# A change to a kernel

A Trainium2 kernel in Tile. Each change is traced through the code before it is run; then its result is given, and at the end why.

## The kernel

This version passes the check below. Parts that the changes do not touch are left out, as marked.

~~~python
from contextlib import ExitStack
import concourse.bass as bass
import concourse.tile as tile
from concourse import mybir
from concourse.masks import make_identity
from concourse._compat import with_exitstack
F32 = mybir.dt.float32
U32 = mybir.dt.uint32
AF = mybir.ActivationFunctionType
ALU = mybir.AluOpType
AX = mybir.AxisListType
PSUM = bass.MemoryType.PSUM
DRAM = bass.MemoryType.DRAM
P = 128
T = 256
Q = 128
NS = T // Q
C = 256
DI = 512
# ... lines 20 to 25 stand in the diff
N2 = 64
TAPS = 4
DTK = 32
NE = 8
FF = 1024
KF = FF // P
ROW = C + 1
@with_exitstack
def tile_conv_attn_hybrid(ctx: ExitStack, tc: tile.TileContext, a: dict, out: bass.AP, cap: int, st: int):
    nc = tc.nc
    mm = nc.tensor.matmul
    act = nc.scalar.activation
    tt = nc.vector.tensor_tensor
    ts = nc.vector.tensor_scalar
    x = a["x"]
    NB, _, L = x.shape
# ... lines 42 to 44 left out
    names = iter(range(10**9))
    def nm(s):
        return f"{s}_{next(names)}"
    const = ctx.enter_context(tc.tile_pool(name="const", bufs=1))
    dram1 = ctx.enter_context(tc.tile_pool(name="dram1", bufs=1, space=DRAM))
    t2_d = dram1.tile([NB, C, L], F32, name="t2_d")
    buf_d = dram1.tile([NSLOT, ROW], F32, name="buf_d")
    ans_d = dram1.tile([NSLOT + 1, C], F32, name="ans_d")
    ident = const.tile([P, P], F32, name="ident")
    make_identity(nc, ident)
    dest_all = const.tile([P, NT // P], U32, name="dest_all")
    def column(value):
        t = const.tile([P, 1], F32, name=nm("col"), tag=nm("col"))
        nc.vector.memset(t, value)
        return t
    one_c = column(1.0)
    eps5_c = column(1e-5)
    EPS = 1.1920928955078125e-07
    epsb_c = column(EPS * 1e-5)
    def mixers(es):
# ... lines 65 to 71 stand in the diff
            src = a[name]
            t = wp.tile(list(src.shape), F32, name=f"w_{name}", tag=f"w_{name}")
            eng.dma_start(t, src)
# ... lines 75 to 89 stand in the diff
        ln_g = load("ln_g")
        ln_b = load("ln_b")
        m_in = load("m_in_w")
        m_cw = load("m_conv_w")
        m_cb = load("m_conv_b")
        m_xp = load("m_xproj_w")
        m_dtw = load("m_dt_w")
        dt_one = load("dt_one")
        neg_a0 = load("m_Alog")
        m_d = load("m_D")
        m_out = load("m_out_w")
        w_out = load("w_out")
        act(neg_a0, neg_a0, AF.Exp)
        ts(neg_a0, neg_a0, -1.0, None, ALU.mult)
        s_in = load("W_in", nc.scalar)
# ... lines 105 to 109 left out
        neg_a1 = load("A_log", nc.scalar)
# ... lines 111 to 126 left out
        mean_c = filled(1.0 / C, [P, P], "mean_c")
        mean_d = filled(1.0 / DI, [P, P], "mean_d")
        ones = filled(1.0, [P, P], "ones")
        def mask(name, base, cm, step):
            t = wp.tile([P, P], F32, name=name, tag=name)
            nc.gpsimd.affine_select(
                out=t, in_=ones, pattern=[[step, P]], compare_op=ALU.is_ge, fill=0.0, base=base, channel_multiplier=cm
# ... lines 134 to 136 left out
        before = mask("before", -1, -1, 1)
        after = mask("after", -1, 1, -1)
        def diagonal(scales, name):
            rows, n = scales.shape
            t = wp.tile([rows, n, rows], F32, name=name, tag=name)
            for i in range(n):
                nc.gpsimd.tensor_scalar(t[:, i], ident[:rows, :rows], scales[:, i : i + 1], None, ALU.mult)
            return t
        diag_d0 = diagonal(m_d, "diag_d0")
        diag_m = diagonal(m_cw.rearrange("p j k -> p (j k)"), "diag_m")
# ... lines 147 to 161 stand in the diff
                    pt_s[:, k * C : (k + 1) * C],
                    w_nat[:, m, k * P : (k + 1) * P],
                    w_gate[:, m],
                    start=m == 0,
                    stop=m == KC - 1,
                )
        nc.scalar.copy(w_gate, pt_s.rearrange("p (k g) -> p k g", k=KC))
        w_cen = wp.tile([P, KC, C], F32, name="w_cen", tag="w_cen")
        w_mean = wp.tile([P, KC], F32, name="w_mean", tag="w_mean")
        for k in range(KC):
            nc.vector.tensor_reduce(w_mean[:, k : k + 1], w_in[:, k], AX.X, ALU.add)
        ts(w_mean, w_mean, -1.0 / C, None, ALU.mult)
        for k in range(KC):
            ts(w_cen[:, k], w_in[:, k], w_mean[:, k : k + 1], None, ALU.add)
        w_res = w_in
        for k in range(KC):
# ... lines 178 to 184 stand in the diff
        nc.scalar.copy(m_inb, pt_s[:, : 2 * KD])
        for k in range(KC):
            ts(m_in[:, k], m_in[:, k], ln_g[:, k : k + 1], None, ALU.mult)
        rank = wp.tile([P, NE], F32, name="rank", tag="rank")
        nc.gpsimd.iota(rank, pattern=[[-1, NE]], base=NE, channel_multiplier=0, allow_small_or_imprecise_dtypes=True)
        base_slot = wp.tile([P, NE], F32, name="base_slot", tag="base_slot")
        nc.gpsimd.iota(
            base_slot, pattern=[[cap, NE]], base=0, channel_multiplier=0, allow_small_or_imprecise_dtypes=True
        )
        seen = wp.tile([P, NE], F32, name="seen", tag="seen")
        nc.gpsimd.memset(seen, 0.0)
        zrow = 1
        zeros = wp.tile([P, zrow * ROW], F32, name="zeros", tag="zeros")
        nc.gpsimd.memset(zeros, 0.0)
        def clear_rows():
            for r in range(0, NSLOT, P * zrow):
                k = min(zrow, (NSLOT - r) // P)
                nc.scalar.dma_start(
                    buf_d[r : r + P * k, :].rearrange("(p k) w -> p (k w)", p=P), zeros[:, : k * ROW]
                )
            nc.scalar.dma_start(ans_d[NSLOT : NSLOT + 1, :], zeros[0:1, :C])
        SETS = "natural_log_exp_and_others"
        nc.scalar.preload_act_table_set(SETS)
        def silus(*tiles):
            for t in tiles:
                tc.keep_in_program_order(act(t, t, AF.Silu))
            return tc.keep_in_program_order(nc.scalar.preload_act_table_set(SETS))
# ... lines 212 to 231 stand in the diff
            if first:
                nc.gpsimd.memset(raw[:, :, : TAPS - 1], 0.0)
            else:
                nc.gpsimd.tensor_copy(raw[:, :, : TAPS - 1], carry[tag])
        def keep(raw, tag):
# ... lines 237 to 279 stand in the diff
                        for k in range(KC):
# ... lines 281 to 291 stand in the diff
                        mm(pi[:, m], diag_m[:, j * TAPS + k], raw[:, j, k : k + T], start=k == 0, stop=k == TAPS - 1)
# ... lines 293 to 317 stand in the diff
                act(e[:, mp * 2 : mp * 2 + 2], pp, AF.Abs)
# ... lines 319 to 434 stand in the diff
            k_.res = res = work([P, KC, T], "res1", 2)
            tt(res, xc, over_channels(rstd), ALU.mult)
            tt(res, res, x1, ALU.add)
            yield
            raw = work([P, KD, TAPS - 1 + T], "raw1")
            rbc = work([P, 1, TAPS - 1 + T], "rbc")
# ... lines 441 to 463 stand in the diff
                        pd[:, s * NH : (s + 1) * NH],
                        xn[:, k, s * Q : (s + 1) * Q],
                        s_in[:, k, o : o + NH],
                        start=k == 0,
                        stop=k == KC - 1,
# ... lines 469 to 507 stand in the diff
            bcs, dt, da = k_.bcs, k_.dt1, k_.da1
            hh = NH // 2
            cc = work([P, T], "cc")
            for g in range(2):
                nc.sync.dma_start(cc[g * N2 : (g + 1) * N2], bcs[N2:])
            halves = [slice(g * N2, (g + 1) * N2) for g in range(2)]
            if k_.c == 0:
                state = work([P, hh, HD], "state", 2)
                nc.gpsimd.memset(state, 0.0)
                carry["state"] = state
# ... lines 518 to 560 stand in the diff
                    px.rearrange("p (h d) -> p h d", h=NH),
                    dt[:, s, :, None].to_broadcast([P, NH, HD]),
# ... lines 563 to 569 stand in the diff
                    mm(po[:, j], diag_d1[:, j], xs[:, j, sl], start=j == 0, stop=False, skip_group_check=True)
                for h in range(NH):
                    mm(half(h), xdt[:, h], decay[:, h], start=False, stop=False, skip_group_check=True)
                for h in range(NH):
# ... lines 574 to 581 stand in the diff
                tt(new, state, dend[:, NH:, None].to_broadcast([P, hh, HD]), ALU.mult)
                tt(new, new, ph, ALU.add)
                carry["state"] = new
                yield
# ... lines 586 to 595 stand in the diff
            t2 = work([P, KC, T], "t2")
            tt(t2, po, over_channels(rr), ALU.mult)
# ... lines 598 to 608 stand in the diff
                        pl[:, s * NE : (s + 1) * NE],
                        xc[:, k, s * Q : (s + 1) * Q],
                        g_w[:, k],
# ... lines 612 to 624 stand in the diff
                return t[:, :, None].to_broadcast([P, NS, NE])
            def along(t):
# ... lines 627 to 637 stand in the diff
            nc.vector.tensor_reduce(top, ex, AX.X, ALU.max)
            nc.vector.tensor_copy(row[:, :, C], top)
            hot = small("hot")
            tt(hot, ex, per(top), ALU.is_equal)
# ... lines 642 to 648 stand in the diff
                mm(o, ones, seen, start=False, stop=s == 0)
                for s2 in range(s):
# ... lines 651 to 656 stand in the diff
            nc.vector.tensor_reduce(slot, hot, AX.X, ALU.add)
            ts(kept, pos, float(cap), None, ALU.is_lt)
            tt(slot, slot, pos, ALU.add)
            ts(slot, slot, float(-NSLOT), None, ALU.add)
            tt(slot, slot, kept, ALU.mult)
            ts(slot, slot, float(NSLOT), None, ALU.add)
            i0 = (b * L + c * T) // P
            nc.vector.tensor_copy(dest_all[:, i0 : i0 + NS], slot)
            for s in range(NS):
                nc.gpsimd.indirect_dma_start(
                    out=buf_d,
                    out_offset=bass.IndirectOffsetOnAxis(ap=dest_all[:, i0 + s : i0 + s + 1], axis=0),
                    in_=row[:, s],
# ... lines 670 to 673 left out
            yield
        def then(*gens):
            for g in gens:
                yield from g
        chunks = []
        for b in range(NB):
            for c in range(NCH):
# ... lines 681 to 721 stand in the diff
        pt_p = es.enter_context(tc.tile_pool(name="pt", bufs=2, space=PSUM))
        ph_p = es.enter_context(tc.tile_pool(name="ph", bufs=4, space=PSUM))
        po_p = es.enter_context(tc.tile_pool(name="po", bufs=2, space=PSUM))
        cp = es.enter_context(tc.tile_pool(name="expert_const", bufs=1))
        one_row = cp.tile([1, P], F32, name="one_row")
        nc.vector.memset(one_row, 1.0)
        zero = cp.tile([P, C], F32, name="zero")
        nc.vector.memset(zero, 0.0)
        nj = st // P
        for e in range(NE):
            w1 = wp.tile([P, KC, FF], F32, name=nm("w1"), tag="w1")
            nc.sync.dma_start(w1, a["w1"][e].rearrange("(k p) f -> p k f", p=P))
            w2 = wp.tile([P, KF, C], F32, name=nm("w2"), tag="w2")
            nc.sync.dma_start(w2, a["w2"][e].rearrange("(k p) d -> p k d", p=P))
            b1 = wp.tile([P, KF], F32, name=nm("b1"), tag="b1")
            nc.sync.dma_start(b1, a["b1"][e])
            b2 = wp.tile([1, C], F32, name=nm("b2"), tag="b2")
            nc.sync.dma_start(b2, a["b2"][e : e + 1])
            for r in range(e * cap, (e + 1) * cap, st):
                rows = wk.tile([P, nj, ROW], F32, name=nm("rows"), tag="rows", bufs=3)
                nc.sync.dma_start(rows, buf_d[r : r + st].rearrange("(j p) w -> p j w", p=P))
# ... lines 743 to 749 left out
                for f in range(KF):
                    ph = ph_p.tile([P, st], F32, name=nm("ph"), tag="ph")
# ... lines 752 to 760 left out
                for j in range(nj):
                    po = po_p.tile([P, C], F32, name=nm("po"), tag="po")
# ... lines 763 to 772 left out
    def combine(es):
        wk = es.enter_context(tc.tile_pool(name="out_work", bufs=3))
        pt_p = es.enter_context(tc.tile_pool(name="out_ps", bufs=6, space=PSUM))
        W = 512
        nj = W // P
        for b in range(NB):
            for c in range(L // W):
                sl = slice(c * W, (c + 1) * W)
                t2 = wk.tile([P, KC, W], F32, name=nm("t2o"), tag="t2o")
                nc.sync.dma_start(t2, t2_d[b].rearrange("(k p) l -> p k l", p=P)[:, :, sl])
                rows = wk.tile([P, nj, C], F32, name=nm("ansrows"), tag="ansrows")
# ... lines 784 to 800 left out
def layouts(i):
    import numpy as np
    def blocks(w):
        w = np.asarray(w)
        return w.reshape(-1, P, w.shape[1]).transpose(1, 0, 2)
    def cols(v):
        return np.asarray(v).reshape(-1, P).T
    def wide(w):
        pad = np.zeros((w.shape[0], DTK - DTR), w.dtype)
# ... lines 810 to 812 left out
    l0 = {k[8:]: np.asarray(v) for k, v in i.items() if k.startswith("L0_conv_")}
    at = {k[8:]: np.asarray(v) for k, v in i.items() if k.startswith("L1_attn_")}
    ff = {k[7:]: np.asarray(v) for k, v in i.items() if k.startswith("L1_ffn_")}
    x = np.asarray(i["x"])
    arrays = {
        "x": x.reshape(x.shape[0], x.shape[1], -1),
        "w_in": blocks(l0["w_in"].T),
        "w_gate": blocks(l0["w_gate"].T),
        "b_gate": cols(l0["b_gate"]),
        "ln_g": cols(l0["ln_g"]),
        "ln_b": cols(l0["ln_b"]),
        "m_in_w": blocks(l0["m_in_w"].T),
        "m_conv_w": blocks(l0["m_conv_w"]),
        "m_conv_b": cols(l0["m_conv_b"]),
# ... lines 827 to 833 stand in the diff
        "W_in": blocks(at["W_in"].T),
        "conv_w": blocks(at["conv_w"][:DI]),
        "conv_b": cols(at["conv_b"][:DI]),
        "conv_w_bc": at["conv_w"][DI:],
        "conv_b_bc": at["conv_b"][DI:][:, None],
        "dt_bias": spread(at["dt_bias"]),
        "A_log": spread(at["A_log"]),
        "Dp": cols(np.repeat(at["Dp"], HD)),
        "gnorm_w": cols(at["gnorm_w"]),
        "norm_w": cols(at["norm_w"]),
        "W_out": blocks(at["W_out"].T),
        "gate_w": blocks(ff["gate_w"]),
        "gate_b": spread(ff["gate_b"]),
        "w1": ff["w1"],
        "b1": ff["b1"].reshape(NE, KF, P).transpose(0, 2, 1),
# ... lines 849 to 852 left out
def kernel(**inputs):
# ... lines 854 to 857 left out
    nb, _, hh, ww = inputs["x"].shape
# ... lines 859 to 871 left out
~~~

## The check

Each version is built for the chip and then run in the instruction-level simulator with its race detector on. The run must end, and the outputs must be finite and agree with the reference within bounds. A version can fail by a data race, a semaphore race, a deadlock, NaN or inf, wrong values, a read of memory that it has not written, or a refusal by the build. The simulator fills memory that was never written with NaN and refuses most reads of bytes that still belong to an earlier tile. Tile gives a tile its slot at its first write; tiles of one tag take their slots in the order in which the code first writes them, while other ready work may be reordered; a deadlock over slots is found when the kernel is built.

## Change 1, to the kernel above

~~~diff
--- before.py
+++ after.py
@@ -20,6 +20,9 @@
 KC = C // P
 KD = DI // P
 NST = 16
+SQ = 4
+R = P // SQ
+NG = DI // R
 DTR = 16
 NH = 8
 HD = 64
@@ -65,7 +68,7 @@
         wp = es.enter_context(tc.tile_pool(name="weights", bufs=1))
         dram2 = es.enter_context(tc.tile_pool(name="dram2", bufs=3, space=DRAM))
         wk = es.enter_context(tc.tile_pool(name="work", bufs=1))
-        pw = es.enter_context(tc.tile_pool(name="pw", bufs=4, space=PSUM))
+        pw = es.enter_context(tc.tile_pool(name="pw", bufs=1, space=PSUM))
         pu = es.enter_context(tc.tile_pool(name="pu", bufs=1, space=PSUM))
         py_p = es.enter_context(tc.tile_pool(name="py", bufs=1, space=PSUM))
         def load(name, eng=nc.sync):
@@ -75,15 +78,18 @@
             return t
         def work(shape, tag, bufs=1):
             return wk.tile(shape, F32, name=nm(tag), tag=tag, bufs=bufs)
-        def bank():
-            return pw.tile([P, 512], F32, name=nm("bank"), tag="w")
+        def bank_a():
+            return pw.tile([P, 512], F32, name=nm("bank_a"), tag="a", bufs=2)
+        def bank_b():
+            return pw.tile([P, 512], F32, name=nm("bank_b"), tag="b", bufs=1)
+        def bank_c():
+            return pw.tile([P, 512], F32, name=nm("bank_c"), tag="c", bufs=2)
         def two(t):
             return t.rearrange("p (m l) -> p m l", m=2)
-        def load_x(b, c):
-            xin = work([P, KC, T], "xin", 3)
-            nc.sync.dma_start(xin, x[b].rearrange("(k p) l -> p k l", p=P)[:, :, c * T : (c + 1) * T])
+        def load_x(k_, tag):
+            xin = work([P, KC, T], tag)
+            nc.sync.dma_start(xin, x[k_.b].rearrange("(k p) l -> p k l", p=P)[:, :, k_.c * T : (k_.c + 1) * T])
             return xin
-        first_x = load_x(0, 0)
         w_in = load("w_in")
         w_gate = load("w_gate")
         b_gate = load("b_gate")
@@ -147,15 +153,15 @@
         diag_d1 = diagonal(s_d, "diag_d1")
         diag_x = diagonal(s_cw.rearrange("p j k -> p (j k)"), "diag_x")
         diag_bc = diagonal(s_cwbc, "diag_bc")
-        pt_s = pw.tile([P, 512], F32, name="setup_t", tag="w")
-        w_nat = wk.tile([P, KC, C], F32, name="w_nat", tag="sq", bufs=1)
+        pt_s = bank_a()
+        w_nat = wk.tile([P, KC, C], F32, name="w_nat", tag="sq", bufs=2)
         for m in range(KC):
             for k in range(KC):
                 nc.tensor.transpose(
                     pt_s[:, (m * KC + k) * P : (m * KC + k + 1) * P], w_in[:, k, m * P : (m + 1) * P], ident
                 )
         nc.scalar.copy(w_nat, pt_s.rearrange("p (m l) -> p m l", m=KC))
-        pt_s = pw.tile([P, 512], F32, name="setup_g", tag="w")
+        pt_s = bank_a()
         for k in range(KC):
             for m in range(KC):
                 mm(
@@ -178,7 +184,7 @@
             blk = w_res[:, k, k * P : (k + 1) * P]
             tt(blk, blk, ident, ALU.add)
         m_inb = wp.tile([P, 2 * KD], F32, name="m_inb", tag="m_inb")
-        pt_s = pw.tile([P, 512], F32, name="setup_b", tag="w")
+        pt_s = bank_a()
         for o in range(2 * KD):
             for k in range(KC):
                 mm(pt_s[:, o : o + 1], m_in[:, k, o * P : (o + 1) * P], ln_b[:, k : k + 1], start=k == 0, stop=k == KC - 1)
@@ -212,20 +218,20 @@
         def inv_sqrt(dst, src, eps, scale=1.0):
             act(dst, src, AF.Ln, bias=eps, scale=scale)
             act(dst, dst, AF.Exp, scale=-0.5)
-        def mean_square(src, mean, nk):
-            sq = work([P, nk, T], "sq") if nk == KC else big()
+        def mean_square(src, mean, sq, bank):
+            nk = sq.shape[1]
             act(sq, src, AF.Square)
             pv = bank()
             for k in range(nk):
                 mm(pv[:, :T], mean, sq[:, k], start=k == 0, stop=k == nk - 1)
             return pv[:, :T]
-        def centred(src):
+        def centred(src, tag, bank):
             pm = bank()
             for k in range(KC):
                 mm(pm[:, :T], mean_c, src[:, k], start=k == 0, stop=k == KC - 1)
-            xc = work([P, KC, T], "xc")
+            xc = work([P, KC, T], f"xc{tag}")
             tt(xc, src, pm[:, None, :T].to_broadcast([P, KC, T]), ALU.subtract)
-            return xc, mean_square(xc, mean_c, KC)
+            return xc, mean_square(xc, mean_c, work([P, KC, T], "sq", 2), bank)
         def over_channels(t):
             return t[:, None, :].to_broadcast([P, KC, T])
         def halo(raw, tag, first):
@@ -237,43 +243,37 @@
             tail = work([raw.shape[0], raw.shape[1], TAPS - 1], f"tail_{tag}", 2)
             nc.gpsimd.tensor_copy(tail, raw[:, :, T:])
             carry[tag] = tail
-        def big(pattern="p (j l) -> p j l", **dims):
-            return work([P, KD * T], "big", 4).rearrange(pattern, **(dims or {"l": T}))
+        def scratch(shape, tag):
+            return dram2.tile(shape, F32, name=nm(tag), tag=tag)
         carry = {}
-        da_bufs = []
-        for i in range(2):
-            t = wp.tile([P, KD, T], F32, name=f"da{i}", tag=f"da{i}")
-            nc.gpsimd.memset(t[:, :, 0:1], 0.0)
-            da_bufs.append(t)
-        da_turn = [0]
         class Chunk:
             pass
         def front0(k_):
             first = k_.c == 0
-            xin = k_.xin
-            pc = two(bank())
+            xin = load_x(k_, "xin")
+            yield
+            pc = two(bank_a())
             for m in range(KC):
                 for k in range(KC):
                     mm(pc[:, m], w_cen[:, k, m * P : (m + 1) * P], xin[:, k], start=k == 0, stop=k == KC - 1)
-            pv = mean_square(pc, mean_c, KC)
-            k_.pre0 = pre0 = work([P, KC + 2 * KD, T], "pre0", 2)
-            pg = two(bank())
+            pv = mean_square(pc, mean_c, work([P, KC, T], "sq", 2), bank_a)
+            yield
+            rstd = work([P, T], "rstd", 3)
+            inv_sqrt(rstd, pv, eps5_c)
+            t = work([P, KC, T], "t")
+            tt(t, pc, over_channels(rstd), ALU.mult)
+            yield
+            k_.pre0 = pre0 = work([P, KC + 2 * KD, T], "pre0")
+            pg = two(bank_a())
             for m in range(KC):
                 for k in range(KC):
                     mm(pg[:, m], w_gate[:, k, m * P : (m + 1) * P], xin[:, k], start=k == 0, stop=k == KC - 1)
-            yield
-            rstd = work([P, T], "rstd")
-            inv_sqrt(rstd, pv, eps5_c)
-            t = work([P, KC, T], "t")
-            tt(t, pc, over_channels(rstd), ALU.mult)
-            for k in range(KC):
-                act(pre0[:, k], pg[:, k], AF.Identity, bias=b_gate[:, k : k + 1])
-            yield
+                act(pre0[:, m], pg[:, m], AF.Identity, bias=b_gate[:, m : m + 1])
             raw = work([P, KD, TAPS - 1 + T], "raw0")
             halo(raw, "raw0", first)
             for half in range(2):
                 for mp in range(2):
-                    pi = two(bank())
+                    pi = two(bank_a())
                     for m in range(2):
                         j = mp * 2 + m
                         o = half * KD + j
@@ -281,11 +281,11 @@
                             mm(pi[:, m], m_in[:, k, o * P : (o + 1) * P], t[:, k], start=k == 0, stop=k == KC - 1)
                         dst = raw[:, j, TAPS - 1 :] if half == 0 else pre0[:, KC + j]
                         act(dst, pi[:, m], AF.Identity, bias=m_inb[:, o : o + 1])
+                    yield
                 if half == 0:
                     keep(raw, "raw0")
-                yield
             for mp in range(2):
-                pi = two(bank())
+                pi = two(bank_a())
                 for m in range(2):
                     j = mp * 2 + m
                     for k in range(TAPS):
@@ -293,25 +293,24 @@
                     act(pre0[:, KC + KD + j], pi[:, m], AF.Identity, bias=m_cb[:, j : j + 1])
                 yield
         def mid0(k_, loaded):
-            xs = k_.pre0[:, KC + KD :]
-            z = k_.pre0[:, :KC]
-            with tc.issue_after(loaded.ins):
-                act(z, z, AF.Exp, scale=-1.0)
-            act(z, z, AF.Ln, bias=one_c)
-            act(z, z, AF.Exp, scale=-1.0)
+            pre0 = k_.pre0
+            xs = pre0[:, KC + KD :]
+            k_.gx_d = scratch([2 * KD, P, T], "gx_d")
+            nc.sync.dma_start(k_.gx_d.rearrange("k p l -> p k l"), pre0[:, KC:])
             rows = DTK + 2 * NST
-            pd = bank()
+            pd = bank_a()
             for k in range(KD):
                 mm(pd[:rows, :T], m_xp[:, k], xs[:, k], start=k == 0, stop=k == KD - 1)
-            dbl = work([rows, T], "dbl", 2)
+            dbl = work([rows, T], "dbl")
             act(dbl, pd[:rows, :T], AF.Identity, bias=dt_one)
-            k_.bc_d = dram2.tile([2, NST, T], F32, name=nm("bc_d"), tag="bc_d")
+            k_.bc_d = scratch([2, NST, T], "bc_d")
             nc.sync.dma_start(k_.bc_d.rearrange("s n l -> (s n) l"), dbl[DTK:rows])
             yield
-            e = big()
-            k_.dt = dt = work([P, KD, T], "dt", 2)
+            e = work([P, KD, T], "mid", 3)
+            w = work([P, KD, T], "mid", 3)
+            dt = work([P, KD, T], "mid", 3)
             for mp in range(2):
-                pp = two(bank())
+                pp = two(bank_a())
                 for m in range(2):
                     j = mp * 2 + m
                     mm(pp[:, m], m_dtw[:, j * P : (j + 1) * P], dbl[: DTR + 1], start=True, stop=True)
@@ -319,116 +318,180 @@
                 act(dt[:, mp * 2 : mp * 2 + 2], pp, AF.Relu)
             act(e, e, AF.Exp, scale=-1.0)
             yield
-            w = big()
+            z = pre0[:, :KC]
+            with tc.issue_after(loaded.ins):
+                act(z, z, AF.Exp, scale=-1.0)
+            act(z, z, AF.Ln, bias=one_c)
+            act(z, z, AF.Exp, scale=-1.0)
+            k_.z_d = scratch([KC, P, T], "z_d")
+            nc.sync.dma_start(k_.z_d.rearrange("k p l -> p k l"), z)
             act(w, e, AF.Identity, bias=one_c)
             nc.vector.scalar_tensor_tensor(e, w, -1.0, e, ALU.add, ALU.subtract)
+            yield
             act(w, w, AF.Ln)
-            nc.gpsimd.tensor_tensor(dt, dt, e, ALU.subtract)
+            tt(dt, dt, e, ALU.subtract)
+            yield
             tt(dt, dt, w, ALU.add)
-            yield
-            if k_.c:
-                k_.e0 = e0 = work([P, KD, NST], "e0")
-                tt(e0, neg_a0, dt[:, :, 0:1].to_broadcast([P, KD, NST]), ALU.mult)
-                act(e0, e0, AF.Exp)
-            yield
-        def scan0(k_):
+            k_.dt_d = scratch([NG, R, T], "dt_d")
+            nc.sync.dma_start(spread_rows(k_.dt_d), dt)
+            yield
+            tt(w, dt, xs, ALU.mult)
+            k_.u_d = scratch([NG, R, T], "u_d")
+            nc.sync.dma_start(spread_rows(k_.u_d), w)
+            yield
+        def spread_rows(d):
+            return d.rearrange("(j g) c l -> (g c) j l", j=KD)
+        da_bufs = []
+        for i in range(2):
+            t = wp.tile([P, SQ, T], F32, name=f"da{i}", tag=f"da{i}")
+            nc.gpsimd.memset(t[:, :, 0:1], 0.0)
+            da_bufs.append(t)
+        turn = iter(range(10**9))
+        sum4 = wp.tile([P, R], F32, name="sum4", tag="sum4")
+        tt(sum4, ident[:, :R], ident[:, R : 2 * R], ALU.add)
+        for i in range(2, SQ):
+            tt(sum4, sum4, ident[:, i * R : (i + 1) * R], ALU.add)
+        owed = []
+        def pay(ins=None):
+            for f in owed:
+                f(ins)
+            owed.clear()
+        def load_j(k_, j):
+            for name, src in (("dt4", k_.dt_d), ("u4", k_.u_d)):
+                t = work([P, SQ, T], name, 2)
+                for q in range(SQ):
+                    nc.sync.dma_start(
+                        t[q * R : (q + 1) * R], src[j * SQ : (j + 1) * SQ].rearrange("g c l -> c g l")
+                    )
+                setattr(k_, name, {**getattr(k_, name, {}), j: t})
+        def load_bc(k_, f):
+            t = work([P, 2, T], "bc4", SQ)
+            for q in range(SQ):
+                for s in range(2):
+                    nc.sync.dma_start(
+                        t[q * R : (q + 1) * R, s], k_.bc_d[s, f * SQ + q, :].partition_broadcast(R)
+                    )
+            return t
+        def joins(k_, j):
+            e0 = work([P, SQ, SQ], "e0", 2)
+            sl = slice(j * SQ, (j + 1) * SQ)
+            nc.gpsimd.tensor_tensor(
+                e0, neg_a0[:, sl], k_.dt4[j][:, :, 0:1].to_broadcast([P, SQ, SQ]), ALU.mult
+            )
+            act(e0, e0, AF.Exp)
+            nc.gpsimd.tensor_tensor(e0, e0, carry["h"][:, sl], ALU.mult)
+            return e0
+        def scan0(k_, after_it):
             first = k_.c == 0
-            dt = k_.dt
-            xs = k_.pre0[:, KC + KD :]
-            u = work([P, KD, T], "u")
-            tt(u, dt, xs, ALU.mult)
-            py = py_p.tile([P, KD, T], F32, name=nm("py"), tag="py")
-            hlast = work([P, KD, NST], "hlast", 2)
-            acc = work([P, KD, T], "acc")
-            before_it = carry.get("h")
-            if not first:
-                e0 = k_.e0
-            def decays(n):
-                da = da_bufs[da_turn[0] % len(da_bufs)]
-                da_turn[0] += 1
-                for j in range(KD):
-                    act(da[:, j, 1:], dt[:, j, 1:], AF.Exp, scale=neg_a0[:, j, n : n + 1])
+            hlast = work([P, NG, SQ], "hlast", 2)
+            bcs = {}
+            e0 = None
+            def decays(u):
+                j, f = divmod(u, SQ)
+                da = da_bufs[next(turn) % len(da_bufs)]
+                for q in range(SQ):
+                    act(
+                        da[:, q, 1:], k_.dt4[j][:, q, 1:], AF.Exp,
+                        scale=neg_a0[:, j * SQ + q, f : f + 1],
+                    )
                 return da
-            def joined(n0, n1):
-                nc.gpsimd.tensor_tensor(e0[:, :, n0:n1], e0[:, :, n0:n1], before_it[:, :, n0:n1], ALU.mult)
-            def add_up(src, start):
-                for mp in range(2):
-                    sl = slice(mp * 2, mp * 2 + 2)
-                    mm(py[:, sl], ident, src[:, sl], start=start, stop=False)
-            if not first:
-                joined(0, NST // 2)
-            after_this = decays(0)
-            for n in range(NST):
-                da = after_this
-                if n + 1 < NST:
-                    after_this = decays(n + 1)
-                bc = work([P, 2, T], "bc", 3)
-                for s in range(2):
-                    nc.sync.dma_start(bc[:, s], k_.bc_d[s, n, :].partition_broadcast(P))
-                ub = pu.tile([P, KD, T], F32, name=nm("ub"), tag="ub")
-                tt(ub, u, bc[:, 0, None, :].to_broadcast([P, KD, T]), ALU.mult)
+            da_next = k_.da if hasattr(k_, "da") else decays(0)
+            for u in range(NST):
+                j, f = divmod(u, SQ)
+                if f == 0:
+                    if j == 0:
+                        bcs = k_.bcs4
+                    gx = work([P, 2, T], "gx", 2)
+                    nc.sync.dma_start(gx, k_.gx_d.rearrange("(s j) p l -> j p s l", s=2)[j])
+                    if not first:
+                        e0 = joins(k_, j)
+                da = da_next
+                bc = bcs[f]
+                ub = pu.tile([P, SQ, T], F32, name=nm("ub"), tag="ub")
+                last = tt(ub, k_.u4[j], bc[:, 0, None, :].to_broadcast([P, SQ, T]), ALU.mult)
                 if not first:
-                    tt(ub[:, :, 0], ub[:, :, 0], e0[:, :, n], ALU.add)
-                h = work([P, KD, T], "h", 3)
+                    last = tt(ub[:, :, 0], ub[:, :, 0], e0[:, :, f], ALU.add)
+                pay(last)
+                h = work([P, SQ, T], "h", 2)
                 nc.vector.tensor_tensor_scan(
-                    h.rearrange("p j l -> p (j l)"),
-                    da.rearrange("p j l -> p (j l)"),
-                    ub.rearrange("p j l -> p (j l)"),
+                    h.rearrange("p g l -> p (g l)"),
+                    da.rearrange("p g l -> p (g l)"),
+                    ub.rearrange("p g l -> p (g l)"),
                     0.0,
                     ALU.mult,
                     ALU.add,
                 )
-                nc.scalar.copy(hlast[:, :, n], h[:, :, T - 1])
-                c_n = bc[:, 1, None, :]
-                if n % 3 == 0:
-                    p = work([P, KD, T], "p", 2)
-                    for mp in range(2):
-                        sl = slice(mp * 2, mp * 2 + 2)
-                        nc.gpsimd.tensor_tensor(p[:, sl], h[:, sl], c_n.to_broadcast([P, 2, T]), ALU.mult)
-                    add_up(p, n == 0)
-                elif n == 1:
-                    tt(acc, h, c_n.to_broadcast([P, KD, T]), ALU.mult)
-                else:
-                    p = work([P, KD, T], "p", 2)
-                    tt(p, h, c_n.to_broadcast([P, KD, T]), ALU.mult)
-                    for mp in range(2):
-                        sl = slice(mp * 2, mp * 2 + 2)
-                        nc.gpsimd.tensor_tensor(acc[:, sl], acc[:, sl], p[:, sl], ALU.add)
-                if n == 1 and not first:
-                    joined(NST // 2, NST)
+                nc.scalar.copy(hlast[:, j * SQ : (j + 1) * SQ, f], h[:, :, T - 1])
+                if u + 1 < NST:
+                    if f == SQ - 2 and j + 1 < KD:
+                        load_j(k_, j + 1)
+                    da_next = decays(u + 1)
+                if j == KD - 1 and after_it:
+                    if f == 0:
+                        after_it.bcs4 = {}
+                    after_it.bcs4[f] = load_bc(after_it, f)
+                    if f == SQ - 2:
+                        load_j(after_it, 0)
+                def weigh(ins, h=h, bc=bc, f=f, j=j, gx=gx):
+                    ps = []
+                    for i in range(0, SQ, 2):
+                        p = work([P, 2, T], "p", 3)
+                        ps += [p[:, 0], p[:, 1]]
+                        op = nc.gpsimd.tensor_tensor(
+                            p, h[:, i : i + 2], bc[:, 1, None, :].to_broadcast([P, 2, T]), ALU.mult
+                        )
+                        if ins is not None and i == 0:
+                            tc.add_manual_dep(
+                                op.ins,
+                                ins.ins.name,
+                                mybir.DependencyInfo(mybir.DependencyClass.Sync, mybir.DependencyReason.DATA),
+                                reason="beside the next scan",
+                            )
+                    if f == 0 and j % 2 == 0:
+                        k_.py = py_p.tile([P, 2, T], F32, name=nm("py"), tag="py")
+                    if f == 0 and j == 0:
+                        k_.g = work([P, KD, T], "g0")
+                    py = k_.py
+                    if f == 0:
+                        mm(py[:, j % 2], diag_d0[:, j], gx[:, 1], start=True, stop=False, skip_group_check=True)
+                    for i in range(SQ):
+                        mm(
+                            py[i * R : (i + 1) * R, j % 2], sum4, ps[i],
+                            start=False, stop=f == SQ - 1 and i == SQ - 1, skip_group_check=True,
+                        )
+                    if f == SQ - 1:
+                        tt(k_.g[:, j], gx[:, 0], py[:, j % 2], ALU.mult)
+                owed.append(weigh)
                 yield
-            add_up(acc, False)
             carry["h"] = hlast
-            for j in range(KD):
-                mm(py[:, j], diag_d0[:, j], xs[:, j], start=False, stop=j % 2 == 1)
-            k_.g = g = big()
-            for mp in range(2):
-                sl = slice(mp * 2, mp * 2 + 2)
-                tt(g[:, sl], k_.pre0[:, KC + mp * 2 : KC + mp * 2 + 2], py[:, sl], ALU.mult)
         def tail0(k_):
-            g, z, xin = k_.g, k_.pre0[:, :KC], k_.xin
-            po = two(bank())
+            xin = load_x(k_, "xtail")
+            z = work([P, KC, T], "z")
+            nc.sync.dma_start(z, k_.z_d.rearrange("k p l -> p k l"))
+            yield
+            po = two(bank_b())
             for m in range(KC):
                 for k in range(KD):
-                    mm(po[:, m], m_out[:, k, m * P : (m + 1) * P], g[:, k], start=k == 0, stop=k == KD - 1)
+                    mm(po[:, m], m_out[:, k, m * P : (m + 1) * P], k_.g[:, k], start=k == 0, stop=k == KD - 1)
             tt(z, z, po, ALU.mult)
             yield
-            po = two(bank())
+            po = two(bank_b())
             for m in range(KC):
                 for k in range(KC):
                     mm(po[:, m], w_res[:, k, m * P : (m + 1) * P], xin[:, k], start=k == 0, stop=False)
                 for k in range(KC):
                     mm(po[:, m], w_out[:, k, m * P : (m + 1) * P], z[:, k], start=False, stop=k == KC - 1)
-            k_.x1 = x1 = work([P, KC, T], "x1")
+            k_.x1 = x1 = z
             nc.scalar.copy(x1, po)
             yield
         def front1(k_):
             first = k_.c == 0
             x1 = k_.x1
-            xc, pv = centred(x1)
-            rstd = work([P, T], "rstd")
+            xc, pv = centred(x1, "1", bank_b)
+            yield
+            rstd = work([P, T], "rstd", 3)
             inv_sqrt(rstd, pv, eps5_c)
-            rboth = work([P, T], "rboth")
+            rboth = work([P, T], "rstd", 3)
             inv_sqrt(rboth, pv, epsb_c, scale=1.0 + EPS)
             xn = work([P, KC, T], "xn")
             tt(xn, xc, over_channels(rboth), ALU.mult)
@@ -441,23 +504,23 @@
             halo(raw, "raw1", first)
             halo(rbc, "rbc", first)
             k_.pre1 = pre1 = work([P, 2 * KD, T], "pre1")
+            pi = bank_b()[:, :T]
+            o = 2 * DI
+            for k in range(KC):
+                mm(pi, s_in[:, k, o : o + P], xn[:, k], start=k == 0, stop=k == KC - 1)
+            nc.scalar.copy(rbc[:, 0, TAPS - 1 :], pi)
+            keep(rbc, "rbc")
             for mp in range(2):
-                pi = two(bank())
+                pi = two(bank_b())
                 for m in range(2):
                     o = DI + (mp * 2 + m) * P
                     for k in range(KC):
                         mm(pi[:, m], s_in[:, k, o : o + P], xn[:, k], start=k == 0, stop=k == KC - 1)
                 nc.scalar.copy(raw[:, mp * 2 : mp * 2 + 2, TAPS - 1 :], pi)
-            pi = bank()[:, :T]
-            o = 2 * DI
-            for k in range(KC):
-                mm(pi, s_in[:, k, o : o + P], xn[:, k], start=k == 0, stop=k == KC - 1)
-            nc.scalar.copy(rbc[:, 0, TAPS - 1 :], pi)
+                yield
             keep(raw, "raw1")
-            keep(rbc, "rbc")
-            yield
             o = 2 * DI + 2 * N2
-            pd = bank()
+            pd = bank_b()
             for s in range(NS):
                 for k in range(KC):
                     mm(
@@ -469,39 +532,42 @@
                     )
             v = work([P, NS, NH], "dv", 2)
             tt(v, pd[:, : NS * NH].rearrange("p (s h) -> p s h", s=NS), s_dtb[:, None].to_broadcast([P, NS, NH]), ALU.add)
+            yield
+            for mp in range(2):
+                pi = two(bank_b())
+                for m in range(2):
+                    o = (mp * 2 + m) * P
+                    for k in range(KC):
+                        mm(pi[:, m], s_in[:, k, o : o + P], xn[:, k], start=k == 0, stop=k == KC - 1)
+                nc.scalar.copy(pre1[:, mp * 2 : mp * 2 + 2], pi)
+            yield
             k_.dt1 = dt = work([P, NS, NH], "dt1", 2)
             e = work([P, NS, NH], "de", 2)
             w = work([P, NS, NH], "dw", 2)
             act(e, v, AF.Abs)
             act(e, e, AF.Exp, scale=-1.0)
             act(w, e, AF.Identity, bias=one_c)
-            nc.vector.scalar_tensor_tensor(e, w, -1.0, e, ALU.add, ALU.subtract)
-            act(w, w, AF.Ln)
-            tt(w, w, e, ALU.subtract)
-            nc.vector.scalar_tensor_tensor(dt, v, 0.0, w, ALU.max, ALU.add)
-            k_.da1 = da = work([P, NS, NH], "da1", 2)
-            tt(da, dt, neg_a1[:, None].to_broadcast([P, NS, NH]), ALU.mult)
-            for mp in range(2):
-                pi = two(bank())
-                for m in range(2):
-                    o = (mp * 2 + m) * P
-                    for k in range(KC):
-                        mm(pi[:, m], s_in[:, k, o : o + P], xn[:, k], start=k == 0, stop=k == KC - 1)
-                nc.scalar.copy(pre1[:, mp * 2 : mp * 2 + 2], pi)
-            yield
             k_.bcs = bcs = work([P, T], "bcs")
-            pi = bank()[:, :T]
+            pi = bank_b()[:, :T]
             for k in range(TAPS):
                 mm(pi, diag_bc[:, k], rbc[:, 0, k : k + T], start=k == 0, stop=k == TAPS - 1)
             act(bcs, pi, AF.Identity, bias=s_cbbc)
+            yield
+            nc.vector.scalar_tensor_tensor(e, w, -1.0, e, ALU.add, ALU.subtract)
+            act(w, w, AF.Ln)
             for mp in range(2):
-                pi = two(bank())
+                pi = two(bank_b())
                 for m in range(2):
                     j = mp * 2 + m
                     for k in range(TAPS):
                         mm(pi[:, m], diag_x[:, j * TAPS + k], raw[:, j, k : k + T], start=k == 0, stop=k == TAPS - 1)
                     act(pre1[:, KD + j], pi[:, m], AF.Identity, bias=s_cb[:, j : j + 1])
                 yield
+            tt(w, w, e, ALU.subtract)
+            nc.vector.scalar_tensor_tensor(dt, v, 0.0, w, ALU.max, ALU.add)
+            k_.da1 = da = work([P, NS, NH], "da1", 2)
+            tt(da, dt, neg_a1[:, None].to_broadcast([P, NS, NH]), ALU.mult)
+            yield
         def ssd(k_):
             sz = k_.pre1[:, :KD]
             xs = k_.pre1[:, KD:]
@@ -518,43 +584,45 @@
             for s in range(NS):
                 sl = slice(s * Q, (s + 1) * Q)
                 state = carry["state"]
-                cum = big("p (h l) -> p h l", l=Q)
+                cum = work([P, NH, Q], "cum")
                 tt(
                     cum,
                     upto[:, None].to_broadcast([P, NH, Q]),
                     da[:, s, :, None].to_broadcast([P, NH, Q]),
                     ALU.mult,
                 )
-                decay = big("p (h l) -> p h l", l=Q)
-                for i in range(2):
-                    seg = bank()
-                    mm(seg, after, cum[:, i * hh : (i + 1) * hh], start=True, stop=True)
-                    act(decay[:, i * hh : (i + 1) * hh], seg.rearrange("p (h l) -> p h l", h=hh), AF.Exp)
-                seg = bank()
-                for g, hs in enumerate(halves):
-                    mm(seg[hs], ones[:, :N2], cum[:, g::2], start=True, stop=True)
-                cdec = work([P, hh, Q], "cdec")
-                act(cdec, seg.rearrange("p (h l) -> p h l", h=hh), AF.Exp)
-                tt(cdec, cdec, cc[:, None, sl].to_broadcast([P, hh, Q]), ALU.mult)
-                yield
-                pe = bank()
+                pe = bank_c()
                 mm(pe[:, :NH], after, da[:, s], start=True, stop=True)
                 for g, hs in enumerate(halves):
                     mm(pe[hs, NH : NH + hh], ones[:, :N2], da[:, s, g::2], start=True, stop=True)
                 dend = work([P, NH + hh], "dend", 2)
                 act(dend, pe[:, : NH + hh], AF.Exp)
-                pg = bank()
+                yield
+                decay = work([P, NH, Q], "decay")
+                for i in range(2):
+                    seg = bank_c()
+                    mm(seg, after, cum[:, i * hh : (i + 1) * hh], start=True, stop=True)
+                    act(decay[:, i * hh : (i + 1) * hh], seg.rearrange("p (h l) -> p h l", h=hh), AF.Exp)
+                seg = bank_c()
+                for g, hs in enumerate(halves):
+                    mm(seg[hs], ones[:, :N2], cum[:, g::2], start=True, stop=True)
+                cdec = work([P, hh, Q], "cdec")
+                act(cdec, seg.rearrange("p (h l) -> p h l", h=hh), AF.Exp)
+                yield
+                tt(cdec, cdec, cc[:, None, sl].to_broadcast([P, hh, Q]), ALU.mult)
+                pg = bank_c()
                 mm(pg[:, :Q], bcs[:N2, sl], cc[:N2, sl], start=True, stop=True)
                 gm = work([P, Q], "gm")
                 tt(gm, pg[:, :Q], upto, ALU.mult)
                 tt(decay, decay, gm[:, None].to_broadcast([P, NH, Q]), ALU.mult)
-                px = bank()
-                for j in range(KD):
-                    nc.tensor.transpose(px[:, j * P : (j + 1) * P], xs[:, j, sl], ident)
-                pb = bank()
+                yield
+                pb = bank_c()
                 nc.tensor.transpose(pb[:, :N2], bcs[:N2, sl], ident[:N2, :N2])
                 bt = work([P, N2], "bt", 2)
                 nc.scalar.copy(bt, pb[:, :N2])
+                px = bank_c()
+                for j in range(KD):
+                    nc.tensor.transpose(px[:, j * P : (j + 1) * P], xs[:, j, sl], ident)
                 xdt = work([P, NH, HD], "xdt")
                 tt(
                     xdt,
@@ -563,7 +631,7 @@
                     ALU.mult,
                 )
                 yield
-                po = bank().rearrange("p (j l) -> p j l", j=KD)
+                po = bank_c().rearrange("p (j l) -> p j l", j=KD)
                 def half(h):
                     return po[h % 2 * HD : (h % 2 + 1) * HD, h // 2]
                 for j in range(KD):
@@ -574,8 +642,9 @@
                     hs, q = halves[h % 2], h // 2
                     mm(half(h), state[hs, q], cdec[hs, q], start=False, stop=h == NH - 1, skip_group_check=True)
                 tt(sz[:, :, sl], sz[:, :, sl], po, ALU.mult)
+                yield
                 tt(xdt, xdt, dend[:, :NH, None].to_broadcast([P, NH, HD]), ALU.mult)
-                ph = bank()[:, : hh * HD].rearrange("p (h d) -> p h d", h=hh)
+                ph = bank_c()[:, : hh * HD].rearrange("p (h d) -> p h d", h=hh)
                 for g, hs in enumerate(halves):
                     mm(ph[hs], bt, xdt[:, g::2], start=True, stop=True)
                 new = work([P, hh, HD], "state", 2)
@@ -586,10 +655,11 @@
         def back1(k_):
             b, c = k_.b, k_.c
             sz = k_.pre1[:, :KD]
-            pm = mean_square(sz, mean_d, KD)
-            rr = work([P, T], "rr")
+            pm = mean_square(sz, mean_d, work([P, KD, T], "cum"), bank_c)
+            rr = work([P, T], "rstd", 3)
             inv_sqrt(rr, pm, eps5_c)
-            po = two(bank())
+            yield
+            po = two(bank_c())
             for m in range(KC):
                 for k in range(KD):
                     mm(po[:, m], s_out[:, k, m * P : (m + 1) * P], sz[:, k], start=k == 0, stop=k == KD - 1)
@@ -598,11 +668,13 @@
             tt(t2, t2, k_.res, ALU.add)
             nc.sync.dma_start(t2_d[b].rearrange("(k p) l -> p k l", p=P)[:, :, c * T : (c + 1) * T], t2)
             yield
-            xc, pv = centred(t2)
-            rstd = work([P, T], "rstd")
+            xc, pv = centred(t2, "2", bank_c)
+            yield
+            rstd = work([P, T], "rstd", 3)
             inv_sqrt(rstd, pv, eps5_c)
             tt(xc, xc, over_channels(rstd), ALU.mult)
-            pl = bank()
+            yield
+            pl = bank_c()
             for s in range(NS):
                 for k in range(KC):
                     mm(
@@ -612,13 +684,6 @@
                         start=k == 0,
                         stop=k == KC - 1,
                     )
-            row = work([P, NS, ROW], "row")
-            pr = two(bank())
-            for s in range(NS):
-                for k in range(KC):
-                    nc.tensor.transpose(pr[:, s, k * P : (k + 1) * P], xc[:, k, s * Q : (s + 1) * Q], ident)
-            nc.scalar.copy(row[:, :, :C], pr)
-            yield
             def small(tag):
                 return work([P, NS, NE], tag, 2)
             def per(t):
@@ -627,11 +692,19 @@
                 return t[:, None].to_broadcast([P, NS, NE])
             ex = small("ex")
             tt(ex, pl[:, : NS * NE].rearrange("p (s e) -> p s e", s=NS), along(g_b), ALU.add)
+            row = work([P, NS, ROW], "row")
+            pr = two(bank_c())
+            for s in range(NS):
+                for k in range(KC):
+                    nc.tensor.transpose(pr[:, s, k * P : (k + 1) * P], xc[:, k, s * Q : (s + 1) * Q], ident)
+            nc.scalar.copy(row[:, :, :C], pr)
+            yield
             r = work([P, 6, NS], "red", 2)
             top, den, best, pos, slot, kept = (r[:, i] for i in range(6))
             nc.vector.tensor_reduce(top, ex, AX.X, ALU.max)
             tt(ex, ex, per(top), ALU.subtract)
             act(ex, ex, AF.Exp)
+            yield
             nc.vector.tensor_reduce(den, ex, AX.X, ALU.add)
             nc.vector.reciprocal(den, den)
             tt(ex, ex, per(den), ALU.mult)
@@ -642,7 +715,8 @@
             tt(hot, hot, along(rank), ALU.mult)
             nc.vector.tensor_reduce(best, hot, AX.X, ALU.max)
             tt(hot, hot, per(best), ALU.is_equal)
-            pp = bank()
+            yield
+            pp = bank_c()
             for s in range(NS):
                 o = pp[:, s * NE : (s + 1) * NE]
                 mm(o, before, hot[:, s], start=True, stop=False)
@@ -651,6 +725,7 @@
                     mm(o, ones, hot[:, s2], start=False, stop=s2 == s - 1)
             for s in range(NS):
                 tt(seen, seen, hot[:, s], ALU.add)
+            yield
             tt(ex, hot, pp[:, : NS * NE].rearrange("p (s e) -> p s e", s=NS), ALU.mult)
             nc.vector.tensor_reduce(pos, ex, AX.X, ALU.add)
             tt(hot, hot, along(base_slot), ALU.mult)
@@ -681,41 +756,41 @@
                 k_ = Chunk()
                 k_.b, k_.c = b, c
                 chunks.append(k_)
-        chunks[0].xin = first_x
         n_chunks = len(chunks)
         def at(i):
             return chunks[i] if 0 <= i < n_chunks else None
         def run(gen):
             for _ in gen:
                 pass
+        def step(gen, times=1):
+            for _ in range(times):
+                next(gen, None)
         run(front0(chunks[0]))
-        run(mid0(chunks[0], silus(chunks[0].pre0)))
-        behind = iter(())
-        for i in range(n_chunks + 1):
-            cur, ahead, last = at(i), at(i + 1), at(i - 1)
-            if ahead:
-                ahead.xin = load_x(ahead.b, ahead.c)
-            first = front0(ahead) if ahead else iter(())
-            second = then(tail0(last), front1(last)) if last else iter(())
-            states = scan0(cur) if cur else iter(range(NST))
-            for n, _ in enumerate(states):
-                next(second, None)
-                next(first, None)
-                if n < 3:
-                    next(first, None)
-                next(behind, None)
-                if n == 3 and ahead:
-                    run(first)
-                    first = mid0(ahead, silus(ahead.pre0))
-                if n == 7 and last:
-                    run(second)
-                    run(behind)
-                    silus(last.pre1, last.bcs)
-                    behind = then(ssd(last), back1(last))
-            run(first)
+        for i in range(-1, n_chunks + 2):
+            cur, one, two_, back, back2 = at(i), at(i + 1), at(i + 2), at(i - 1), at(i - 2)
+            pres = ([one.pre0] if one else []) + ([back2.pre1, back2.bcs] if back2 else [])
+            loaded = silus(*pres) if pres else None
+            lead = then(
+                mid0(one, loaded) if one else iter(()), front0(two_) if two_ else iter(())
+            )
+            second = then(tail0(back), front1(back)) if back else iter(())
+            third = then(ssd(back2), back1(back2)) if back2 else iter(())
+            units = scan0(cur, one) if cur else iter(range(NST))
+            for u, _ in enumerate(units):
+                step(third, 2 if u % 2 else 1)
+                step(lead)
+                step(second)
+                if u == 0:
+                    pass
+            for g in (third, lead, second):
+                run(g)
+            if not cur:
+                pay()
+            if i == -1:
+                chunks[0].bcs4 = {f: load_bc(chunks[0], f) for f in range(SQ)}
+                load_j(chunks[0], 0)
             if i == 0:
                 clear_rows()
-        run(behind)
     def experts(es):
         wp = es.enter_context(tc.tile_pool(name="expert_w", bufs=2))
         wk = es.enter_context(tc.tile_pool(name="expert_work", bufs=2))
@@ -827,7 +902,7 @@
         "m_xproj_w": blocks(wide(l0["m_xproj_w"].T)),
         "m_dt_w": np.concatenate([l0["m_dt_w"].T, l0["m_dt_b"][None]]),
         "dt_one": np.eye(DTK + 2 * NST, dtype=np.float32)[:, DTR : DTR + 1],
-        "m_Alog": blocks(l0["m_Alog"]),
+        "m_Alog": l0["m_Alog"].reshape(NG, R, SQ, SQ).transpose(3, 1, 0, 2).reshape(P, NG, SQ),
         "m_D": cols(l0["m_D"]),
         "m_out_w": blocks(l0["m_out_w"].T),
         "w_out": blocks(l0["w_out"].T),
~~~

### Trace

1. Hunks in order.
- Constants: SQ=4, R=32, NG=16.
- Pool `pw`: tags a (2), b (1), c (2) replace w (4). `load_x` takes a tag with one slot.
- Setup uses `bank_a`; "sq" gets 2 slots; `mean_square` and `centred` take a bank; `big` goes; `scratch` in `dram2` is added.
- `front0`: loads its own x; "pre0" has one slot.
- `mid0`: spills gx, z, dt, u to DRAM; "mid" has 3 slots.
- `scan0`: partitions become (q, c); new `load_j`, `load_bc`, `joins`, deferred `weigh` and `pay`, `sum4`; `py` is [P,2,T].
- `tail0`, `front1` on `bank_b`; `ssd`, `back1` on `bank_c`, reordered.
- The driver is a deeper pipeline, i from -1; `m_Alog` has a new layout.

2. PSUM banks: a 2, b 1, c 2, `ub` 4×256×4 = 4 KiB = 2, `py` 2×256×4 = 2 KiB = 1. Total 8 of 8, which fits.

3. SBUF work pool, KiB per partition. xin 2, xtail 2, sq 4, rstd 3, t 2, pre0 10, raw0 4.05, dbl 1, mid 12 (40); dt4 8, u4 8, bc4 8, gx 4, h 8, p 6, g0 4, z 2 (48); xc1 2, xc2 2, xn 2, res1 4, raw1 4.05, rbc 1, pre1 8, bcs 1, cc 1 (25); state 2, cum 4, decay 4, cdec 2, gm 0.5, bt 0.5, xdt 2, t2 2, row 2 (19); small tags about 2. The sum is about 134. The old version: xin 6, big 16, pre0 20, dt 8, u 4, acc 4, bc 6, h 12, p 8, x1 2, sq 2, xc 2, three rstd-like tags 3, dbl 2, t 2, raw0 4 (101), plus the shared layer-1 tags of about 32, so about 134 too. No real growth.

4. Layout. `m_Alog` [512,16] reshaped (g, c, f, q) and transposed to (q, c, g, f): partition q·32+c, state f·4+q. `load_bc` reads `bc_d[s, f * SQ + q]` into partitions q·32.., matching. `spread_rows` is `(j g) c l -> (g c) j l`: source partition p = g·32+c of block j lands at row j·4+g, channel j·128+g·32+c. `load_j` copies rows j·4..j·4+3 to all four quadrants, and `scale=neg_a0[:, j * SQ + q, f]` uses the same group index. The indices agree.

5. `py` accumulation. At f=0 the `diag_d0` matmul has start=True over all 128 partitions, clearing the bank's bits and setting those of column half j%2. The `sum4` matmuls into `py[i * R : (i + 1) * R]` (start partitions 0, 32, 64, 96) add. For odd j the start clears the bits of half 0, whose group is finished; the data stays, as the Trainium skill's "PSUM — Partial Sum Buffer" states, and the `k_.g` read shares the bank and is ordered by Tile's bank tracking. Values hold.

6. `pay` timing. `weigh` of unit u runs inside unit u+1. Unit 15's weigh of chunk i runs at u=0 of the next scan, before `step(second)` starts `tail0`, whose read of `k_.g` comes at its second step. After the last chunk, at i = n_chunks, `units` is `iter(range(NST))`; `tail0(back)` runs inside that loop, and `if not cur: pay()` comes only after `run(g)`. Question: is `k_.g[:, 3]` of the last chunk read before it is written? `tail0` issues `mm(po[:, m], m_out[:, k, ...], k_.g[:, k])` for k=3 at u=1 of that iteration, while the weigh with j=3, f=3 is still in `owed`. In trace order the read precedes `tt(k_.g[:, j], gx[:, 0], py[:, j % 2])`. That slice of this tile has not been written: a stale read at run time. It needs a kernel that builds, so slot orders come next.

7. Tag "bc4", 4 slots. At u=12 (j=3, f=0) `after_it.bcs4[0] = load_bc(...)` is the fifth tile and needs a slot of the current four. Current bc[0] is last read by weigh(12), traced at u=13's `pay`. bc[1], bc[2] and bc[3] are last read at weighs 13, 14, 15. The DMA waits for a release by later-traced work. Does that work depend on the DMA? Weigh(12) needs `h`, "p" and its manual dependency on u=13's `ub`, which needs u4[3] and current bc[1]. These do not need the new tile as data. Other ready work may be reordered, so this alone closes no cycle.

8. Tag "pre1", one slot, and "bcs", one slot. In iteration i, `front1(back)` writes a new `pre1` while `ssd(back2)` and `back1(back2)` read the old one. `third` steps 1.5 per unit. ssd has 5 yields per s plus the closing one, about 12; back1's last read of `sz` is in its second step, about step 14, u≈9. `second`: tail0 takes 3 steps, front1 first writes `pre1` at its seventh step, overall step 10, u=9, after `third` in that unit. Cumulative steps of third through u=9: 15. The counted yields per s are after dend, cdec, decay, xdt, sz, state: 6, so 12; back1 step 13 is the mean square, step 14 the `po` matmuls, run at u=9. The old tile's readers are traced first. `bcs` is written later still. No cycle.

9. Tag "cum": back1's square tile follows both ssd tiles. Tag "res1" has 2 slots: written at u=4 of iteration i, read at u=9 of i+1, when two are live. Fits. Tag "z" (x1): last read `tt(res, res, x1)` in the same iteration. Tag "pre0": `front0(two_)` writes it after mid0's last read, in the same `lead` generator. "g0": new tile at weigh(0), first written at weigh(3), u=4, after tail0's read at u=1.

10. Single bank b. `centred` reads `pm` into `xc` before `mean_square` writes the next bank; `pv` is read by two `inv_sqrt` before the next `bank_b`. Banks a: `pc`, `pv` live, `pg` written after `t`. Banks c: `pm`/`pv`, `pl` read before `pr`. All within slots.

11. Tag "rstd", 3 slots: each tile is read within its step, with at most two live in front1. "dt4"/"u4", 2 slots: j+1 loaded at f=2, when j-1 is finished. "gx", 2 slots: gx(j+1) at f=0 with gx(j) live and gx(j-1) released. "h": two live. `scratch` tiles live at most three iterations (z_d: mid0 at i-1, tail0 at i+1). Fits.

12. Operands. `tt(sum4, ident[:, :R], ...)` starts both inputs at partition 0. GpSimd ops touch only SBUF. `tt(ub[:, :, 0], ..., e0)` has one PSUM input. `carry["h"]` is set when the `for` exhausts scan0, before the next `joins`. The manual dependency passes `op.ins` first with the earlier instruction's name; its direction convention is not printed. If it makes the `ub` op wait for the GpSimd op, that op needs the previous `h`, the previous unit's `bc` and a "p" slot, so no cycle forms either way.

13. Weighing. No slot cycle was found; the "bc4" ordering and the manual edge leave a possible build deadlock. The fault of step 6 is certain on every schedule: the last chunk's `tail0` reads `k_.g[:, 3]` before the deferred weigh writes it. The one "g0" slot held earlier chunks' tiles, so those bytes still belong to an earlier tile, and the simulator is expected to refuse the read.

Verdict before the run: it reads memory that it has not written, or goes out of bounds (chance of passing: 4 in 100).

### Result

The version read memory that it had not written, or went out of bounds.

~~~text
RuntimeError: Attempt to read data for sbuf tensor g0_12510_55203 (id: 8005) accessed memory that's potentially conflicting with
  - g0_12330_54417 (line 80, id: 7886)
~~~

## Trying a fix

Step 6 found this fault: `g0_12510_55203` is the last chunk's `k_.g`, read by `tail0` while its fourth block's weigh is still in `owed`; `g0_12330_54417` is the previous chunk's tile in the one "g0" slot. A repair must call `pay()` before that iteration's steps.

~~~diff
--- before.py
+++ after.py
@@ -776,4 +776,6 @@
             second = then(tail0(back), front1(back)) if back else iter(())
             third = then(ssd(back2), back1(back2)) if back2 else iter(())
+            if not cur:
+                pay()
             units = scan0(cur, one) if cur else iter(range(NST))
             for u, _ in enumerate(units):
@@ -785,6 +787,4 @@
             for g in (third, lead, second):
                 run(g)
-            if not cur:
-                pay()
             if i == -1:
                 chunks[0].bcs4 = {f: load_bc(chunks[0], f) for f in range(SQ)}
~~~

The last weigh now writes `k_.g[:, 3]` before `tail0` is stepped, and Tile can order the read after it. Iterations with a `cur` are unchanged: `scan0` pays at u=0. At i = -1 and i = n_chunks + 1 the list is empty. No tile, slot or space is added, and the version already built. The remaining risk is a race or wrong values that the refused read hid; the index check of step 4 makes that small. Chance of passing: 90 in 100.

The patched version passed the check.

The run confirms that paying before the drain trip's steps removes the refused read and leaves results within bounds; the patched version was not run on a chip. The patch cures the fault. It moves the last weigh ahead of `tail0`'s loads in trace order, which the fault does not need, and keeps the change whole. The "must" of the try was too strict: a `pay()` at u=1, before `step(second)` reaches the read of `k_.g`, would also serve.

## Why change 1 failed

Tile orders a read after a write only when the write is traced first; here, as the code shows, the last chunk's read came first and nothing made it wait. Before the change all of `g` was written at the end of `scan0`, before that chunk's `tail0`. A chip would be harmed too: the matmul would use the previous chunk's channels 384 to 511 (not run).

The trace in hindsight. Step 6 found the cause; step 13 tied it to the single `g0` slot. Step 8 first said "ssd has 5 yields per s plus the closing one" and then recounted 6 per s, 12 in all, which is right. Step 10's "`centred` reads `pm` into `xc`" and step 8's count of 15 steps through u=9 hold. Step 8 is false on `pre1`: `front1` first writes it at its sixth step, overall step 9, u=8, which is before `back1`'s `po` matmuls read the old tile at u=9, so the old tile's readers are not all traced first; the build shows that no cycle formed all the same. Step 11's "each tile is read within its step" is false for `rr` in `back1`, which is read one step after it is written. The kernel built, which settles the slot-cycle doubts over "bc4" (step 7) and the manual edge (step 12); the patched version keeps both and passed. Step 12 rested on an unprinted direction convention, step 3 on rounded sizes and left-out shapes, step 5 on Tile's bank tracking.

To carry over. When a change defers work into a list that the next loop trip pays, run the drain trips by hand and check that the final payment is traced before the first reader of what it writes.
